# A change to a kernel

A Trainium2 kernel in raw Bass. Each change is traced through the code before it is run; then its result is given, and at the end why.

## The inputs

From the reference program:

~~~python
kernel_name = 'mk_gnn_resnorm_d4_gnn_r8_a44f54'
~~~

The reference program's inputs, by name, type and shape:

~~~text
x: float32 [6250, 128]
src: int32 [206250]
dst: int32 [206250]
edge_attr_64: float32 [206250, 64]
L0_gnn_W1: float32 [320, 128]
L0_gnn_b1: float32 [128]
L0_gnn_W2: float32 [128, 128]
L0_gnn_b2: float32 [128]
L0_gnn_U1: float32 [256, 128]
L0_gnn_c1: float32 [128]
L0_gnn_U2: float32 [128, 128]
L0_gnn_c2: float32 [128]
L0_gnn_gamma: float32 [128]
L0_gnn_beta: float32 [128]
L1_gnn_W: float32 [128, 128]
L1_gnn_att_src: float32 [4, 32]
L1_gnn_att_dst: float32 [4, 32]
L1_gnn_gat_bias: float32 [128]
L1_gnn_skip_W: float32 [128, 128]
L1_gnn_skip_b: float32 [128]
L1_gnn_ln_g: float32 [128]
L1_gnn_ln_b: float32 [128]
L2_gnn_W_src: float32 [128, 128]
L2_gnn_b_src: float32 [128]
L2_gnn_W_dst: float32 [128, 128]
L2_gnn_b_dst: float32 [128]
L2_gnn_W_val: float32 [128, 128]
L2_gnn_b_val: float32 [128]
L2_gnn_attn_l: float32 [4, 32]
L2_gnn_attn_r: float32 [4, 32]
L3_gnn_W: float32 [128, 128]
L3_gnn_att_src: float32 [8, 16]
L3_gnn_att_dst: float32 [8, 16]
L3_gnn_bias: float32 [128]
L3_gnn_gamma: float32 [128]
L3_gnn_beta: float32 [128]
~~~

## The kernel

This version passes the check below. Parts that the changes do not touch are left out, as marked.

~~~python
import concourse.bass as bass
from concourse import mybir
from contextlib import ExitStack
def gnn_program(nc, A, out):
    fp32 = mybir.dt.float32
    i32 = mybir.dt.int32
    ALU = mybir.AluOpType
    ACT = mybir.ActivationFunctionType
    AX = mybir.AxisListType
    P = 128
    N = out.shape[0]
    ED = A["edge_attr_64"].shape[0]
    K = A["src"].shape[2]
    CH = A["src"].shape[0]
    TILES = K * CH
    PAIRS = CH // 2
    GR = -(-K // 2)
    NP = A["x_cols"].shape[1]
    Q = 4
    BLK = Q * P
    NS = NP // BLK
    H, F = 8, 16
    FW = F + 1
    MW = H * FW
    SW = MW + H
    RW = SW + H
    JH = H * K
# ... lines 28 to 31 left out
    BATCH = [(0, 4), (4, 8), (8, 12), (12, K)]
    HALF = 8
# ... lines 34 to 41 left out
    with ctx:
        def sb(name, shape, dt=fp32):
            return ctx.enter_context(nc.sbuf_tensor(name, shape, dt))
# ... lines 45 to 54 left out
        rows = [dram("rows0", (NP, P))] + [dram(f"rows{l}", (NBLK * P, SW)) for l in (1, 2, 3)]
# ... lines 56 to 58 left out
        joins_all = dram("joins_all", (CH, JOIN))
        rel_all = dram("rel_all", (CH, K * P))
        acc = sb("acc", [P, NB + 2, SW])
        xT = sb("xT", [P, NP])
        G = sb("G", [P, 2, K, SW])
        msg = sb("msg", [P, 2, K, SW])
# ... lines 65 to 67 left out
        jtab = sb("jtab", [1, CH * GR], i32)
# ... lines 69 to 79 left out
        adz = part(GR * (JH + K - 1)).rearrange("p (g c) -> p g c", g=GR)
# ... lines 81 to 106 left out
        own_rows = part(3 * Q * MW).rearrange("p (r q n) -> p r q n", r=3, q=Q)
# ... lines 108 to 112 left out
        def ring(flat, at, count, width=BLK):
            return flat[:, at:at + count * width].rearrange("p (r n) -> p r n", r=count)
        lent = slice(NP - K * P, NP)
        spread = [[membT, second if l else xT[:, lent].rearrange("p (k n) -> p k n", k=K)] for l in range(4)]
# ... lines 117 to 121 left out
        assert 2 * Q * RW + 3 * BLK <= 2 * K * SW and 5 * BLK <= 2 * K * P and 3 * BLK <= K * P
# ... lines 123 to 135 left out
        iota = sb("iota", [P, P])
        number = sb("partition_numbers", [P, 1])
# ... lines 138 to 159 left out
        t_int = acc_flat[0:CH, 0:TE].bitcast(i32)
        t_flt = acc_flat[0:CH, TE:2 * TE]
        t_marks = acc_flat[0:CH, 2 * TE:2 * TE + 3 * K * P].rearrange("p (m n) -> p m n", m=3)
# ... lines 163 to 165 left out
        t_join = acc_flat[0:CH, TJ:TJ + JOIN]
        t_small = acc_flat[0:CH, TJ + JOIN:TJ + JOIN + 8 * S1].rearrange("p (m k) -> p m k", m=8)
# ... lines 168 to 173 left out
        b1rep = scratch[:, SO + 7 * P:SO + 8 * P]
        t_bias = scratch[0:1, SO + 8 * P:SO + 8 * P + 3 * RW].rearrange("p (l n) -> p l n", l=3)
        assert SO + 8 * P + 3 * RW <= 2 * K * SW
        assert TW + P <= (NB + 2) * SW
        ps = ctx.enter_context(nc.psum_tensor("ps", [P, 8, BLK], fp32))
        ps_sum = [ps[:, 2 + g // 3, (g % 3) * SW:(g % 3 + 1) * SW] for g in range(GR)]
        ps_pre = [ps[:, 0, :], ps[:, 1, :], ps[:, 5, :], ps[:, 6, :]]
        ps_sc = [ps[:, b, 0:P] for b in range(2)]
        ps_fac = ps[:, 6, 3 * P:3 * P + 2 * H]
        ps_run = ps[0:1, 6, 0:2 * H * S1]
# ... lines 184 to 191 stand in the diff
        n_weighed, n_y_rows, f_relu_rows = ps[:, 0:2, :], ps[:, 6:8, :], ps[:, 4:6, :]
        loaded = sem("inputs_loaded")
        first_loaded = sem("first_inputs_loaded")
        x_loaded = [sem(f"features_loaded{k}") for k in range(4)]
        row0_stored = [sem(f"first_rows_stored{k}") for k in range(4)]
        gather_paced = sem("gather_paced")
        built = sem("constants_built")
        cleared = sem("weights_cleared")
        targets_in = sem("targets_loaded")
        step = sem("vector_setup_step")
# ... lines 202 to 207 left out
        iota_kept = sem("counts_kept")
# ... lines 209 to 213 left out
        memb_ready = chunk_sem("membership_ready")
# ... lines 215 to 218 left out
        messages = chunk_sem("messages_ready")
        summed = [chunk_sem(f"window_sums_of_part{p}_ready") for p in range(3)]
        added = [chunk_sem(f"window_sums_added{g}") for g in range(GR)]
# ... lines 222 to 236 left out
        fac_out, fac_spread, fac_used = (chunk_sem(f"factor_{w}") for w in ("turned", "spread", "applied"))
        max_first, max_ready, softened = chunk_sem("maxima_with_carry"), chunk_sem("maxima_ready"), chunk_sem("scores_softened")
        diff_ready, wgt_ready, wgt_turned = chunk_sem("differences_ready"), chunk_sem("weights_ready"), chunk_sem("weights_turned")
        maxf_ready, maxf_turned, maxf_kept = (chunk_sem(f"first_maxima_{w}") for w in ("ready", "turned", "kept"))
# ... lines 241 to 259 left out
        CHUNK_ROWS = [slice(0, CH // 16 * 16), slice(CH // 16 * 16, CH)]
# ... lines 261 to 282 left out
        def past(l, c):
            return 2 + CH * l + c
        def gpast(l, c):
            return 2 + CH * (l - 1) + c
        @block.sync
        def _(sp):
# ... lines 289 to 294 left out
            for k in range(4):
                d = slice(XP[k] * BLK, XP[k + 1] * BLK)
                load(xT[:, d], A["x_cols"][:, d], x_loaded[k])
                if k == 0:
                    load(b1rep, A["L0_gnn_b1"].rearrange("(o n) -> o n", o=1).to_broadcast([P, P]), first_loaded)
# ... lines 300 to 309 left out
            for counter in counters:
                sp.sem_inc(counter, 1)
# ... lines 312 to 330 left out
            for k, name in enumerate(REP):
                load(reps[:, k, :], A[name].rearrange("(o n) -> o n", o=1).to_broadcast([P, P]))
            load(t_skip, A["L1_gnn_skip_b"].rearrange("(o n) -> o n", o=1).to_broadcast([P, P]))
            sp.wait_ge(cleared, 1)
            for k, name in enumerate(("L1_gnn_W", "L2_gnn_W_val", "L3_gnn_W")):
                load(wext[:, k, 0:MW].rearrange("p (h f) -> p h f", h=H)[:, :, 0:F],
                     A[name].rearrange("p (h f) -> p h f", h=H))
            load(t_bias[:, 1, 0:MW].rearrange("p (h f) -> p h f", h=H)[:, :, 0:F],
# ... lines 339 to 349 left out
            def spread_targets(l, c, b):
                sp.dma_start(spread[l][b].rearrange("p k n -> p (k n)"),
                             rel_all[bass.ds(c, 1), :].to_broadcast([P, K * P])).then_inc(spread_in[b], 16)
            def load_marks(l, c, b):
                sp.dma_start(marks[0:JH, b, :], marks_all[bass.ds(c * K, K), :].unsqueeze(0)
                             .to_broadcast([H, K, 3 * P])).then_inc(marks_loaded[b], 16)
                sp.dma_start(join[0:1, b, :], joins_all[bass.ds(c, 1), :]).then_inc(marks_loaded[b], 16)
            def edges(l, c, b, h, last=False):
                if last:
                    return
                if l == 0:
                    sp.wait_ge(pre_ready[3], past(0, c))
                    spread_targets(l, c + 2, b)
                    load_edge_features(c + 2, b)
                sp.wait_ge(gathered[l // 2][b], 16 * K * (PAIRS * (l % 2) + h + 1))
                load_indices(l, c + 2, b)
                if l:
                    sp.wait_ge(dst_done, gpast(l, c))
                    spread_targets(l, c + 2, b)
                    sp.wait_ge(max_ready, gpast(l, c))
                    sp.wait_ge(maxf_ready, gpast(l, c))
                    sp.wait_ge(carry_ready, gpast(l, c))
                    load_marks(l, c + 2, b)
            def load_rows(l, s):
# ... lines 374 to 384 left out
                if l == 1:
                    sp.dma_start(own_rows[:, r, 0:n, :],
                                 rows[1][d, 0:MW].rearrange("(q p) c -> p q c", p=P)).then_inc(own_in[r], 16)
# ... lines 388 to 393 left out
            def store_table(l, s):
# ... lines 395 to 397 left out
                sp.dma_start(rows[l + 1][s * BLK:s * BLK + n * P, :].rearrange("(q p) c -> p q c", p=P),
                             tab[:, r, 0:n, 0:SW]).then_inc(stored[r], 16)
            def node_stage(l):
                sp.wait_ge(summed[2], past(l, CH - 1))
# ... lines 402 to 429 left out
            for l in range(4):
# ... lines 431 to 437 left out
                edges(l, 0, 0, 0)
                with sp.Fori(0, PAIRS - 2) as i:
                    edges(l, 2 * i + 1, 1, i)
                    edges(l, 2 * i + 2, 0, i + 1)
                edges(l, CH - 3, 1, PAIRS - 2)
                if l == 0:
                    sp.wait_ge(pre_ready[3], past(0, CH - 1))
# ... lines 445 to 458 left out
        def _(pool):
            nc.gpsimd.memset(ones[:, :], 1.0).then_inc(built, 1)
            nc.gpsimd.iota(iota[:, :], [[1, P]], base=0, channel_multiplier=0,
                           allow_small_or_imprecise_dtypes=True).then_inc(built, 1)
            nc.gpsimd.iota(number[:, :], [[0, 1]], base=0, channel_multiplier=1,
# ... lines 464 to 467 left out
            nc.gpsimd.memset(t_bias[:, :, 0:MW].rearrange("p l (h f) -> p l h f", h=H)[:, :, :, F], 1.0).then_inc(built, 1)
            pool.wait_ge(built, 5)
            pool.sem_inc(cleared, 1)
# ... lines 471 to 479 left out
                                    base=0, pattern=[[-2 * F, H // 2], [0, 2]], channel_multiplier=1).then_inc(built, 1)
            pool.wait_ge(built, 9)
            nc.gpsimd.affine_select(out=head4[:, :].rearrange("p (a b) -> p a b", b=2), in_=head4[:, :]
                                    .rearrange("p (a b) -> p a b", b=2), compare_op=ALU.is_ge, fill=0.0,
                                    base=2 * F - 1, pattern=[[2 * F, H // 2], [0, 2]],
                                    channel_multiplier=-1).then_inc(built, 1)
            nc.gpsimd.memset(minus_half[:, :], -0.5).then_inc(built, 1)
            def edges(l, c, b, h, early=False):
                pool.wait_ge(idx_loaded[b], 16 * (PAIRS * l + h + 1))
# ... lines 489 to 494 stand in the diff
                        bass.IndirectOffsetOnAxis(idx[:, b, t:t + 1], 0)).then_inc(gathered[l // 2][b], 16)
            def base_rows(l, s):
                g = NS * l + s
                n, x = QN[s], g % 3
                pool.wait_ge(x_in[x], 16 * (ring_uses(g, 3) + 1))
                if s >= 2:
                    pool.wait_ge(n_var[0], g - 1)
                if l == 0:
                    nc.gpsimd.tensor_tensor(rowsof(s_base[:, g % 2, 0:n * P]), rowsof(s_x[:, x, 0:n * P]),
                                            reps[:, 2, :].unsqueeze(1).to_broadcast([P, n, P]), ALU.add).then_inc(n_base, 1)
                else:
                    pool.wait_ge(own_in[x], 16 * (len([k for k in range(NS, g) if k % 3 == x]) + 1))
                    pool.wait_ge(n_sel, 1 if s < PART else 2)
                    nc.gpsimd.tensor_tensor(
                        s_base[:, g % 2, 0:n * P].rearrange("p (q h f) -> p q h f", q=n, h=H),
                        own_rows[:, x, 0:n, :].rearrange("p q (h f) -> p q h f", h=H)[:, :, :, 0:F],
                        shares(0, s).unsqueeze(3).to_broadcast([P, n, H, F]), ALU.mult).then_inc(n_base, 1)
            def residual_rows(l, s):
# ... lines 513 to 518 left out
                nc.gpsimd.tensor_tensor(rowsof(s_xb[:, x, 0:n * P]), rowsof(s_x[:, x, 0:n * P]),
                                        reps[:, 4 + l, :].unsqueeze(1).to_broadcast([P, n, P]), ALU.add).then_inc(n_xb, 1)
# ... lines 521 to 542 left out
            for l in range(4):
                if l:
                    pool.wait_ge(summed[2], past(l - 1, CH - 1))
# ... lines 546 to 553 left out
                for b in range(2):
                    edges(l, b, b, 0, early=True)
                with pool.Fori(0, PAIRS - 1) as i:
                    for b in range(2):
                        edges(l, 2 * i + 2 + b, b, i + 1)
# ... lines 559 to 568 left out
        def _(pe):
            mm = nc.tensor.matmul
            pe.wait_ge(first_loaded, 16 * 3)
            for s in range(NS):
# ... lines 573 to 576 left out
                for q in range(Q):
                    n = s * BLK + q * P
                    last = mm(ps[:, s % 2, q * P:(q + 1) * P], xT[:, n:n + P], w1[:, 0, :], start=True, stop=True)
                last.then_inc(row0_out, 1)
            for j in range(NBLK + 1):
# ... lines 582 to 584 left out
                last = mm(ps[:, 6 + k % 2, (j % 4) * P:(j % 4 + 1) * P], xT[:, P * j:P * (j + 1)], w1[:, 1, :],
                          start=True, stop=True)
                if j % 4 == 3 or j == NBLK:
                    last.then_inc(btab_out, 1)
            def late_setup():
                pe.wait_ge(loaded, 16 * N_LOADS)
                pe.wait_ge(step, STEP_ATT)
                for k, w in enumerate((0, 0, 1, 2, 3, 3)):
                    mm(ps[:, 7, k * H:(k + 1) * H], wT[:, w, :], atts[:, k, :], start=True, stop=True)
                mm(ps[0:1, 7, 48:56], col("L2_gnn_b_src"), atts[:, 2, :], start=True, stop=True)
                mm(ps[0:1, 7, 56:64], col("L2_gnn_b_dst"), atts[:, 3, :], start=True, stop=True)
                mm(ps[0:1, 7, 64:192], col("L0_gnn_b2"), u1[:, 1, :], start=True, stop=True)
                mm(ps[:, 7, 192:320], w2t, u1[:, 1, :], start=True, stop=True).then_inc(setup_pe, 1)
                pe.wait_ge(setup_copied, 1)
# ... lines 599 to 608 stand in the diff
                              msg[:, b, k, 0:width], start=k % 2 == 0, stop=k % 2 == 1 or k == K - 1)
                    for p in range(3):
                        if k + 1 == PARTED[p][1]:
                            last.then_inc(summed[p], 1)
            def window_numbers(c):
                return nc.values_load_multi_w_load_instructions(
                    jtab[0:1, bass.ds(c * GR, GR)], engines=(pe.engine,), min_val=0, max_val=NB - 1,
                    skip_runtime_bounds_check_because="targets are node numbers")[1]
            def pre(c, b, j, win):
                pe.wait_ge(pre_added[j], past(0, c - 1))
                for k in range(*BATCH[j]):
                    o = ps_pre[j][:, (k - BATCH[j][0]) * P:(k - BATCH[j][0] + 1) * P]
                    mm(o, spread[0][b][:, k, :], btab[:, bass.ds(win[k // 2], 1), :].rearrange("p o f -> p (o f)"),
                       start=True, stop=False)
                    h = k // HALF
                    last = mm(o, ef[:, b, (k - h * HALF) * P:(k - h * HALF + 1) * P], w1e[:, h, :], start=False, stop=True)
                last.then_inc(pre_ready[j], 1)
            def preactivations(c, b, h):
                win = window_numbers(c)
                pe.wait_ge(ef_loaded[b], 32 * (h + 1))
                pe.wait_ge(spread_ready, past(0, c))
                for j in range(4):
                    pre(c, b, j, win)
# ... lines 632 to 638 stand in the diff
                    pe.wait_ge(spread_ready, past(l, c))
                    pe.wait_ge(sc_copied, gpast(l, c - 2))
                for k in range(k0, k1):
                    last = mm(ps_sc[b][0:JH, :], adz[:, k // 2, K - 1 - k:K - 1 - k + JH], spread[l][b][:, k, :],
# ... lines 643 to 657 stand in the diff
                    last = mm(ps_col[0:JH, w:w + 1], carry[0:1, w * JH:(w + 1) * JH], ones[0:1, 0:1],
                              start=True, stop=True)
                last.then_inc(carry_out, 1)
                if l == 1:
                    pe.wait_ge(maxf_ready, gpast(l, c))
# ... lines 663 to 682 stand in the diff
                    pe.wait_ge(n_aggT_in, s)
                for q in range(QN[s]):
                    last = nc.tensor.transpose(n_aggT[:, q * P:(q + 1) * P], acc[:, 2 * (Q * s + q) + 1, 0:P], ident[:, :])
                last.then_inc(n_aggT_out, 1)
            def hidden_products(s):
                d = cols_of(s)
                n = QN[s] * P
                if d.stop > lent.start:
                    pe.wait_ge(features_back, 16)
                if s:
# ... lines 693 to 699 left out
            def update(l, s):
# ... lines 701 to 705 left out
                for q in range(QN[s]):
                    f = slice(q * P, (q + 1) * P)
                    if l == 0:
                        last = mm(n_update[:, f], s_hid[:, s % 2, f], u2[:, :], start=True, stop=True)
                    else:
                        mm(n_update[:, f], xT[:, s * BLK + q * P:s * BLK + (q + 1) * P], wsk[:, :],
                           start=True, stop=False)
                        last = mm(n_update[:, f], ones[0:1, :], reps[0:1, 3, :], start=False, stop=True)
                last.then_inc(n_upd, 1)
            def turn_rows(l, s):
# ... lines 716 to 719 left out
                for q in range(QN[s]):
                    f = slice(q * P, (q + 1) * P)
                    last = nc.tensor.transpose(n_turned[:, f], s_new[:, g % 3, f], ident[:, :])
                last.then_inc(n_newT, 1)
            def table_products(l, s):
# ... lines 725 to 728 left out
                for q in range(QN[s]):
                    n = s * BLK + q * P
                    last = mm(n_tab[q // 2][:, (q % 2) * RW:(q % 2 + 1) * RW], xT[:, n:n + P], wext[:, l, :],
                              start=True, stop=True)
                last.then_inc(n_tab_out, 1)
# ... lines 734 to 752 left out
                        turn_rows(l, s)
            for l in range(4):
                if l:
                    pe.wait_ge(added[GR - 1], past(l - 1, CH - 1))
                    node_stage(l - 1)
                    pe.wait_ge(n_tab_in, NS * l)
                else:
                    pe.wait_ge(btab_ready, NBLK // 4 + 1)
                    late_setup()
                if l:
# ... lines 763 to 773 stand in the diff
                    pe.wait_ge(b_in, s)
                for q in range(QN[s]):
                    last = nc.tensor.transpose(n_turned[:, q * P:(q + 1) * P], s_t[:, s % 2, q * P:(q + 1) * P],
                                               ident[:, :])
                last.then_inc(n_newT, 1)
            for s in range(NS):
                pe.wait_ge(f_res, s + 1)
                if s >= 2:
                    pe.wait_ge(n_xnew, OUTER + s - 1)
                for q in range(QN[s]):
                    last = nc.tensor.transpose(ps[:, s % 2, q * P:(q + 1) * P], s_t[:, s % 2, q * P:(q + 1) * P],
                                               ident[:, :])
                last.then_inc(n_newT, 1)
        @block.scalar
        def _(act):
# ... lines 789 to 794 left out
            for k in range(NBLK // 4 + 1):
# ... lines 796 to 798 left out
                src = ps[:, 6 + k % 2, :].rearrange("p (j f) -> p j f", j=4)
# ... lines 800 to 803 left out
            def window_numbers(c):
                return nc.values_load_multi_w_load_instructions(
                    jtab[0:1, bass.ds(c * GR, GR)], engines=(act.engine,), min_val=0, max_val=NB - 1,
                    skip_runtime_bounds_check_because="targets are node numbers")[1]
            def pad_scores(l, c):
                win = window_numbers(c)
                act.wait_ge(dst_done, gpast(l, c - 1))
                for g in range(GR):
                    last = copy(adz[:, g, K - 1:K - 1 + JH].rearrange("p (h k) -> p h k", k=K)[:, :, 0],
                                adt[:, bass.ds(win[g] + 1, 1), :].rearrange("p o h -> p (o h)"))
                last.then_inc(adz_ready, 1)
            def relu(c, b, j):
                act.wait_ge(pre_added[j], past(0, c))
# ... lines 817 to 821 left out
            def attention(l, c, b, h, ahead=True):
                act.wait_ge(gathered[l // 2][b], 16 * K * (PAIRS * (l % 2) + h + 1))
                copy(sflat[:, :].rearrange("p (h k) -> p h k", h=H),
                     G[:, b, :, MW:SW].rearrange("p k h -> p h k")).then_inc(sc_kept, 1)
                if ahead:
                    pad_scores(l, c + 1)
                act.wait_ge(seg_fwd, gpast(l, c))
                copy(pair_sm[0:JH, 0:P], ps_sc[b][0:JH, :]).then_inc(sc_copied, 1)
                act.wait_ge(fac_diff, gpast(l, c))
                nc.scalar.activation(factor[0:1, 2 * H:3 * H], factor[0:1, 2 * H:3 * H], ACT.Exp).then_inc(fac_exp, 1)
                if l == 1:
                    act.wait_ge(maxf_turned, gpast(l, c))
                    copy(msg[:, b, :, MW:SW].rearrange("p k h -> p h k"),
                         ps_max.rearrange("p (h k) -> p h k", h=H)).then_inc(maxf_kept, 1)
                act.wait_ge(diff_ready, gpast(l, c))
                nc.scalar.activation(wgt[0:JH, :], diff[0:JH, :], ACT.Exp).then_inc(wgt_ready, 1)
            def edges(l, c, b, h, ahead=True):
                if l == 0:
                    mlp(c, b)
                else:
                    attention(l, c, b, h, ahead)
            def normalise(dst, src, k, r, n, signal):
                for q in range(n):
                    f = slice(q * P, (q + 1) * P)
                    last = nc.scalar.activation(dst[:, f], src[:, f], ACT.Identity, bias=shift[:, k, r, q:q + 1],
                                                scale=rstd[:, k, r, q:q + 1])
                last.then_inc(signal, 1)
# ... lines 849 to 879 left out
            def keep_scores(l, s):
# ... lines 881 to 883 left out
                ad = tab[:, g % 2, 0:n, SW:RW]
                if l == 0:
                    copy(own_src[:, s * Q:s * Q + n, :], tab[:, g % 2, 0:n, MW:SW])
# ... lines 887 to 921 left out
            for l in range(4):
                if l:
                    act.wait_ge(added[GR - 1], past(l - 1, CH - 1))
# ... lines 925 to 929 left out
                edges(l, 0, 0, 0)
                with act.Fori(0, PAIRS - 1) as i:
                    edges(l, 2 * i + 1, 1, i)
                    edges(l, 2 * i + 2, 0, i + 1)
                edges(l, CH - 1, 1, PAIRS - 1, ahead=False)
# ... lines 935 to 946 left out
            def last_rows(s):
# ... lines 948 to 951 left out
                normalise(s_new[:, g % 3, :], ps[:, s % 2, :], 0, s % 2, QN[s], n_xnew)
# ... lines 953 to 960 left out
        def _(dve):
# ... lines 962 to 971 left out
            def first_rows(s):
                dve.wait_ge(row0_out, s + 1)
                if s >= 4:
                    dve.wait_ge(row0_stored[s % 4], 16 * (s // 4))
                tt(rowsof(scratch[:, (s % 4) * BLK:(s % 4 + 1) * BLK]), rowsof(ps[:, s % 2, :]),
                   b1rep.unsqueeze(1).to_broadcast([P, Q, P]), ALU.add).then_inc(row0_ready, 1)
            dve.wait_ge(first_loaded, 16 * 3)
            for s in range(NS):
                first_rows(s)
            dve.wait_ge(targets_in, 16 * 3)
            link(ts(jtab[0:1, :].rearrange("p (c g) -> p c g", c=CH),
# ... lines 983 to 997 stand in the diff
                                               (head4, "L2_gnn_attn_r"), (head8, "L3_gnn_att_src"), (head8, "L3_gnn_att_dst"))):
                    o = ts(atts[:, k, :], m[:, :], col(name), None, ALU.mult)
                link(tt(reps[:, 3, :], reps[:, 3, :], t_skip, ALU.add))
            def tables():
                link(nc.vector.tensor_copy(t_flt, t_int))
                by_tile = t_flt[:, 1:TE].rearrange("p (k n) -> p k n", k=K)
                m3 = t_marks[:, :, :]
                tt(m3[:, 0, 1:K * P], t_flt[:, 2:TE], t_flt[:, 1:TE - 1], ALU.not_equal)
                tt(m3[:, 1, :].rearrange("p (k n) -> p k n", k=K), by_tile, by_tile[:, :, 0:1].to_broadcast([CH, K, P]),
                   ALU.not_equal)
                tt(m3[:, 2, :].rearrange("p (k n) -> p k n", k=K), by_tile, by_tile[:, :, P - 1:P].to_broadcast([CH, K, P]),
# ... lines 1009 to 1011 left out
                first, last = by_tile[:, :, 0], by_tile[:, :, P - 1]
# ... lines 1013 to 1017 left out
                tt(single, first, last, ALU.is_equal)
                link(tt(cont[:, 1:K], first[:, 1:K], last[:, 0:K - 1], ALU.is_equal))
# ... lines 1020 to 1027 left out
                for k, (dst, src) in enumerate(((fwd[:, :, 1:S1], both), (bwd[:, :, 0:K], back), (c_in, cont), (c_back, nxt))):
                    o = ts(dst, src.unsqueeze(1).to_broadcast([CH, H, K]), 1.0, BIG, ALU.subtract, ALU.mult)
# ... lines 1030 to 1033 left out
            def extend_weights():
                dve.wait_ge(setup_pe, 1)
                nc.vector.tensor_copy(wext[:, :, MW:RW], ps[:, 7, 0:6 * H].rearrange("p (l n) -> p l n", l=3))
                nc.vector.tensor_copy(t_bias[:, 1, MW:RW], ps[0:1, 7, 48:64])
                nc.vector.tensor_copy(b2_u1[0:1, :], ps[0:1, 7, 64:192])
                nc.vector.tensor_copy(w2u[:, :], ps[:, 7, 192:320]).then_inc(setup_copied, 1)
                dve.wait_ge(setup_pe, 2)
                nc.vector.tensor_copy(biasrep[:, :, :].rearrange("p l n -> p (l n)"), ps[:, 7, 0:3 * RW]).then_inc(setup_copied, 1)
            def window_numbers(c):
                return nc.values_load_multi_w_load_instructions(
                    jtab[0:1, bass.ds(c * GR, GR)], engines=(dve.engine,), min_val=0, max_val=NB - 1,
# ... lines 1045 to 1048 left out
            def rescale(l, c, win):
                dve.wait_ge(fac_spread, gpast(l, c))
                two = acc[:, bass.ds(win[0], 2), :]
                dve.wait_ge(added[GR - 1], past(l, c - 1))
                if l == 1:
                    tt(two[:, :, MW:SW], two[:, :, MW:SW], fspread[:, H:2 * H].unsqueeze(1).to_broadcast([P, 2, H]), ALU.mult)
                a = two[:, :, 0:MW].rearrange("p w (h c) -> p w h c", h=H)
                tt(a, a, fspread[:, 0:H].unsqueeze(1).unsqueeze(3).to_broadcast([P, 2, H, FW]), ALU.mult).then_inc(fac_used, 1)
            def add_sums(l, c, win, g0, g1):
                width = (P + 1, SW, MW, MW)[l]
                for g in range(g0, g1):
                    if g == 0 and l:
                        dve.wait_ge(fac_used, gpast(l, c))
                    else:
                        dve.wait_ge(added[g - 1], past(l, c) if g else past(l, c - 1))
                    a = acc[:, bass.ds(win[g] + 1, 1), 0:width].rearrange("p o n -> p (o n)")
                    tt(a, a, ps_sum[g][:, 0:width], ALU.add).then_inc(added[g], 1)
            def mlp(c, b, h, prev=True, ahead=True):
                if ahead:
                    spread_membership(0, 1 - b, h + b)
                if prev:
                    win = window_numbers(c - 1)
                dve.wait_ge(gathered[0][b], 16 * K * (h + 1))
                for j in range(4):
                    k0, k1 = BATCH[j]
                    dve.wait_ge(pre_ready[j], past(0, c))
                    o = tt(msg[:, b, k0:k1, 0:P], G[:, b, k0:k1, 0:P],
                           ps_pre[j][:, 0:(k1 - k0) * P].rearrange("p (k f) -> p k f", k=k1 - k0),
                           ALU.add)
                    o.then_inc(pre_added[j], 1)
                dve.wait_ge(pre_added[3], past(0, c))
                dve.sem_inc(messages, 1)
                if prev:
                    dve.wait_ge(summed[2], past(0, c - 1))
                    add_sums(0, c - 1, win, 0, GR)
                if ahead:
                    make_membership(0, c + 1, 1 - b)
            def hk(a):
# ... lines 1087 to 1105 stand in the diff
                dve.wait_ge(sc_ready, gpast(l, c))
                scan(sm, brk, ps_sc[b][0:JH, :], -BIG, ALU.add, ALU.max).then_inc(seg_fwd, 1)
# ... lines 1108 to 1116 stand in the diff
                dve.wait_ge(seg_all, gpast(l, c))
                scan(fwd, join[0:1, b, 0:HS], ps_run[:, 0:HS], -BIG, ALU.add, ALU.max).then_inc(run_fwd, 1)
                scan(bwd[:, ::-1], join[0:1, b, HS:2 * HS][:, ::-1], ps_run[:, HS:2 * HS][:, ::-1], -BIG,
                     ALU.add, ALU.max).then_inc(run_back, 1)
                dve.wait_ge(run_fwd, gpast(l, c))
                dve.wait_ge(run_back, gpast(l, c))
                nc.vector.tensor_copy(hk(ps_run[:, 0:HS])[:, :, 0], hk(fwd)[:, :, K]).then_inc(run_kept, 1)
                both = runs[0:1, 0:2 * (HS + 1)].rearrange("p (w n) -> p w n", w=2)[:, :, 0:HS]
                both = both.rearrange("p w (h k) -> p w h k", h=H)[:, :, :, 0:K]
                tt(carry[0:1, :].rearrange("p (w h k) -> p w h k", w=2, h=H), both,
                   join[0:1, b, 2 * HS:JOIN].rearrange("p (w h k) -> p w h k", w=2, h=H), ALU.add).then_inc(carry_ready, 1)
                dve.wait_ge(carry_ready, gpast(l, c))
                if prev:
                    dve.wait_ge(fac_spread, gpast(l, c - 1))
                c0 = hk(carry[0:1, 0:JH])[:, :, 0]
                nc.vector.tensor_copy(factor[0:1, 0:H], c0).then_inc(fac_max, 1)
                tt(factor[0:1, H:2 * H], c0, hk(bwd)[:, :, 0], ALU.max).then_inc(fac_raw, 1)
                dve.wait_ge(fac_max, gpast(l, c))
                dve.wait_ge(fac_raw, gpast(l, c))
                f2 = factor[0:1, 0:2 * H]
# ... lines 1137 to 1142 stand in the diff
                dve.wait_ge(max_first, gpast(l, c))
                stt(top, nl, ps_col[0:JH, 1:2], top, ALU.add, ALU.max).then_inc(max_ready, 1)
                dve.wait_ge(max_ready, gpast(l, c))
                if l == 1:
                    stt(maxf[0:JH, :], brk, -1.0 / BIG, top, ALU.mult, ALU.mult).then_inc(maxf_ready, 1)
                    dve.wait_ge(maxf_ready, gpast(l, c))
                else:
                    dve.sem_inc(maxf_ready, 1)
                dve.wait_ge(sc_copied, gpast(l, c))
                both = pair_sm[0:JH, :]
                stt(both, both, SLOPE, both, ALU.mult, ALU.max).then_inc(softened, 1)
                dve.wait_ge(softened, gpast(l, c))
# ... lines 1155 to 1168 stand in the diff
                else:
                    attention(l, c, b, h, prev, ahead)
            def finish_edges(l):
                win = window_numbers(CH - 1)
                if l:
                    keep_factor(l, CH - 1)
                    rescale(l, CH - 1, win)
                dve.wait_ge(summed[0], past(l, CH - 1))
                add_sums(l, CH - 1, win, 0, 3)
                dve.wait_ge(summed[2], past(l, CH - 1))
                add_sums(l, CH - 1, win, 3, GR)
                dve.wait_ge(added[GR - 1], past(l, CH - 1))
# ... lines 1181 to 1199 left out
            def all_sums(dst, a, j0, j1, step=1):
                def cols_at(p0, p1, i):
                    v = acc[p0:p1, 2 * j0 + i:2 * j1 + i - 1:2, :]
                    return v[:, :, a] if step == 1 else v[:, :, 0:MW].rearrange("p j (h f) -> p j h f", h=H)[:, :, :, a]
# ... lines 1204 to 1212 left out
            def counts_of_all():
                nc.vector.memset(adt[0:64, 2 * NBLK:2 * NBLK + 1, :], 0.0)
                number, inverse, some = (counts[:, m, :] for m in range(3))
                all_sums(number, P, 0, NBLK)
                then(ts(inverse, number, 1.0, None, ALU.max))
                then(nc.vector.reciprocal(inverse, inverse))
                tt(some, number, inverse, ALU.mult).then_inc(n_counts, 1)
            def own_scores(part):
# ... lines 1221 to 1226 left out
                all_sums(by_head(e1), slice(MW, SW), j0, j1)
# ... lines 1228 to 1232 left out
                tt(sel[:, :, d], em[:, 0:2, d], em[:, 2:3, d].to_broadcast([P, 2, n]), ALU.subtract).then_inc(n_dm, 1)
            def own_shares(part):
# ... lines 1235 to 1242 left out
                o = tt(sel[:, :, d], sel[:, :, d], zsum[:, d].unsqueeze(1).to_broadcast([P, 2, n]), ALU.mult)
# ... lines 1244 to 1254 left out
            def weighed(e, w, dst=None):
                n = w.shape[1]
                f = of_heads(e)
                return tt(f if dst is None else dst, f, w.unsqueeze(3).to_broadcast([P, n, H, F]), ALU.mult)
# ... lines 1259 to 1262 left out
            def means(s):
                e = both_halves(s, 0, P)
                inv = counts[:, 1, s * Q:s * Q + QN[s]].unsqueeze(2).to_broadcast([P, QN[s], P])
                tt(e, e, inv, ALU.mult).then_inc(n_agg, 1)
            def shared_sums(s):
                g = NS + s
                weighed(both_halves(s, 0, MW), shares(1, s), wide(n_weighed[:, g % 2, 0:QN[s] * P], QN[s])).then_inc(n_agg, 1)
# ... lines 1270 to 1282 left out
            def residual(l, s):
# ... lines 1284 to 1288 left out
                if l < 2:
                    dve.wait_ge(n_y, g + 1)
                    then(tt(rowsof(y), rowsof(y), reps[:, l, :].unsqueeze(1).to_broadcast([P, n, P]), ALU.mult))
# ... lines 1292 to 1300 left out
            def value_sums(s):
                g = NS * 2 + s
                weighed(both_halves(s, 0, MW), weights_of(s), wide(n_weighed[:, g % 2, 0:QN[s] * P], QN[s])).then_inc(n_agg, 1)
            def table(l, s):
# ... lines 1305 to 1310 left out
                for h in range(-(-n // 2)):
                    m = min(2, n - 2 * h)
                    o = tt(tab[:, r, 2 * h:2 * h + m, :], n_tab[h][:, 0:m * RW].rearrange("p (q n) -> p q n", q=m),
                           biasrep[:, l, :].unsqueeze(1).to_broadcast([P, m, RW]), ALU.add)
# ... lines 1315 to 1361 left out
            for l in range(4):
# ... lines 1363 to 1368 left out
                if l == 0:
                    tables()
                    dve.wait_ge(loaded, 16 * N_LOADS)
                    late_setup()
                    assert done[0] == STEP_ATT, done
                    extend_weights()
                    for k in range(4):
                        dve.wait_ge(row0_stored[k], 16 * len(range(k, NS, 4)))
                    link(nc.vector.memset(msg[:, :, :, P:P + 1], 1.0))
                    dve.wait_ge(built, N_BUILT)
# ... lines 1379 to 1386 stand in the diff
                    make_membership(0, 0, 0)
                    edges(l, 0, 0, 0, prev=False)
                    dve.wait_ge(tables_in, 16 * 8)
                nc.vector.memset(acc[:, :, :], 0.0).then_inc(acc_clear, 1)
                dve.wait_ge(acc_clear, l + 1)
                if l:
                    edges(l, 0, 0, 0, prev=False)
                with dve.Fori(0, PAIRS - 1) as i:
                    edges(l, 2 * i + 1, 1, i)
                    edges(l, 2 * i + 2, 0, i + 1)
                edges(l, CH - 1, 1, PAIRS - 1, ahead=False)
                finish_edges(l)
            inverse_weights(1e-16, 1e-30, 0)
            for t in SLOTS:
# ... lines 1401 to 1403 left out
                if s is not None:
                    if s >= 2:
                        dve.wait_ge(n_newT, OUTER + s - 1)
                    weighed(both_halves(s, 0, MW), weights_of(s),
# ... lines 1408 to 1419 left out
            for t in SLOTS:
                s = at(t, 0)
                if s is not None:
                    dve.wait_ge(n_newT, OUTER + NS + s + 1)
                    moments(ps[:, s % 2, :], 0, s % 2, QN[s], n_var[0])
# ... lines 1425 to 1438 left out
def kernel(**inputs):
# ... lines 1440 to 1442 left out
    P, K = 128, 13
    a = {k: np.ascontiguousarray(v) for k, v in inputs.items()}
    n = a["x"].shape[0]
    edges = a["src"].shape[0]
    chunks = -(-edges // (P * K))
    pad = chunks * P * K - edges
# ... lines 1449 to 1465 left out
    before = np.concatenate([np.full((1, 1), -1, rows.dtype), rows[:-1, -1:]])
# ... lines 1467 to 1477 left out
~~~

## The check

Each version is built for the chip and then run in the instruction-level simulator with its race detector on. The run must end, and the outputs must be finite and agree with the reference within bounds. A version can fail by a data race, a semaphore race, a deadlock, NaN or inf, wrong values, a read of memory that it has not written, or a refusal by the build. The simulator fills memory that was never written with NaN and refuses most reads of bytes that still belong to an earlier tile. The race detector takes semaphore waits and drains, with what follows from them, as order. Queue order serves between TensorE's matmuls and transposes, except in the row-tile case below; on another engine it does not order a compute instruction's write after an earlier compute instruction's read, whatever the distance. It also counts as data races, when nothing orders them, two engines on one PSUM bank and 32-partition quadrant, reads included; two matmuls from different row tiles of one tiling mode into one bank and quadrant; and two Pool instructions in which different Q7 cores both read or both write the same 16 partitions, the cores being counted from each operand's start partition. A wait on an engine's compute instruction covers its earlier compute instructions. Most reads of SBUF or PSUM bytes last written under another tensor's name are refused, padding included.

## Change 1, to the kernel above

~~~diff
--- before.py
+++ after.py
@@ -184,8 +184,8 @@
         ps_col = ps[:, 6, 2 * P:2 * P + 2]
         ps_wgt = ps[:, 7, 0:JH]
         ps_max = ps[:, 7, P:P + JH]
-        ps_iota = ps[:, 7, 3 * P:4 * P]
-        ps_number = ps[:, 7, 2 * P:2 * P + 1]
+        ps_iota = [ps[:, 5 if l else 7, 3 * P:4 * P] for l in range(4)]
+        ps_number = [ps[:, 5 if l else 7, 2 * P:2 * P + 1] for l in range(4)]
         n_aggT, n_hidden, n_update, n_turned = (ps[:, k, :] for k in range(4))
         n_tab = [ps[:, 4 + k, 0:2 * RW] for k in range(2)]
         n_some = ps[0:NBLK, 4, 0:P]
@@ -489,6 +489,12 @@
                 if not early:
                     pool.wait_ge(messages, past(l, c - 2))
                 pool.sem_inc(gather_paced, 1)
+                if not early:
+                    if l == 0:
+                        pool.wait_ge(summed[0], past(l, c - 2))
+                    else:
+                        pool.wait_ge(summed[2], past(l, c - 3))
+                    pool.sem_inc(gather_paced, 1)
                 for t in range(K):
                     nc.gpsimd.indirect_dma_start(
                         G[:, b, t, 0:rows[l].shape[1]], None, rows[l],
@@ -599,10 +605,16 @@
                 mm(ps[:, 7, 0:3 * RW], ones[0:1, :], t_bias.rearrange("p l n -> p (l n)"),
                    start=True, stop=True).then_inc(setup_pe, 1)
                 pe.wait_ge(setup_copied, 2)
-            def sums(l, c, b, width, parts):
-                pe.wait_ge(memb_ready, past(l, c))
-                pe.wait_ge(added[GR - 1], past(l, c - 1))
-                for k in range(K):
+            def sums(l, c, b, k0=0, k1=K):
+                width = (P + 1, SW, MW, MW)[l]
+                if k0 == 0:
+                    pe.wait_ge(memb_ready, past(l, c))
+                    pe.wait_ge(added[GR - 1], past(l, c - 1))
+                    if l:
+                        pe.wait_ge(messages, past(l, c))
+                    if l == 1:
+                        pe.wait_ge(maxf_kept, gpast(l, c))
+                for k in range(k0, k1):
                     if l == 0 and k in (0, 4, 8, 12):
                         pe.wait_ge(hidden[k // 4], past(0, c))
                     last = mm(ps_sum[k // 2][:, 0:width], memb[:, b, k * P:(k + 1) * P],
@@ -632,7 +644,7 @@
             def mlp(c, b, h, ahead=True):
                 if ahead:
                     preactivations(c + 1, 1 - b, h + b)
-                sums(0, c, b, P + 1, None)
+                sums(0, c, b)
             def target_scores(l, c, b, k0, k1):
                 if k0 == 0:
                     pe.wait_ge(adz_ready, gpast(l, c))
@@ -643,15 +655,19 @@
                               start=k == 0, stop=False)
                 if k1 == K:
                     last.then_inc(dst_done, 1)
-            def attention(l, c, b, ahead=True):
+            def attention(l, c, b, prev=True, ahead=True):
                 pe.wait_ge(sc_kept, gpast(l, c))
                 mm(ps_sc[b][0:JH, :], sflat[:, :], ident[:, :], start=False, stop=True).then_inc(sc_ready, 1)
+                if prev:
+                    sums(l, c - 1, 1 - b, 0, 4)
                 pe.wait_ge(seg_all, gpast(l, c))
                 for w, e, s in ((0, P - 1, 1), (1, 0, 0)):
                     last = mm(ps_run[:, w * H * S1:(w + 1) * H * S1].rearrange("p (h k) -> p h k", h=H)[:, :, s:s + K],
                               segm[0:JH, e:e + 1], ident[0:JH, 0:JH].rearrange("p (h k) -> p h k", h=H),
                               start=True, stop=True)
                 last.then_inc(ends_out, 1)
+                if prev:
+                    sums(l, c - 1, 1 - b, 4, 6)
                 pe.wait_ge(run_kept, gpast(l, c))
                 pe.wait_ge(carry_ready, gpast(l, c))
                 for w in range(2):
@@ -663,20 +679,18 @@
                     nc.tensor.transpose(ps_max, maxf[0:JH, :], ident[0:JH, 0:JH]).then_inc(maxf_turned, 1)
                 pe.wait_ge(wgt_ready, gpast(l, c))
                 nc.tensor.transpose(ps_wgt, wgt[0:JH, :], ident[0:JH, 0:JH]).then_inc(wgt_turned, 1)
-                if ahead:
-                    target_scores(l, c + 1, 1 - b, 0, K)
                 pe.wait_ge(memb_ready, past(l, c))
                 pe.wait_ge(fac_less, gpast(l, c))
                 mm(ps_fac, memb[0:1, b, 0:P], factor[0:1, 2 * H:4 * H], start=True, stop=True).then_inc(fac_out, 1)
-                pe.wait_ge(messages, past(l, c))
-                if l == 1:
-                    pe.wait_ge(maxf_kept, gpast(l, c))
-                sums(l, c, b, SW if l == 1 else MW, None)
-            def edges(l, c, b, h, ahead=True):
+                if prev:
+                    sums(l, c - 1, 1 - b, 6, K)
+                if ahead:
+                    target_scores(l, c + 1, 1 - b, 0, K)
+            def edges(l, c, b, h, prev=True, ahead=True):
                 if l == 0:
                     mlp(c, b, h, ahead)
                 else:
-                    attention(l, c, b, ahead)
+                    attention(l, c, b, prev, ahead)
             def turn_means(s):
                 pe.wait_ge(n_agg, s + 1)
                 if s:
@@ -763,11 +777,13 @@
                     target_scores(l, 0, 0, 0, K)
                 else:
                     preactivations(0, 0, 0)
-                edges(l, 0, 0, 0)
+                edges(l, 0, 0, 0, prev=False)
                 with pe.Fori(0, PAIRS - 1) as i:
                     edges(l, 2 * i + 1, 1, i)
                     edges(l, 2 * i + 2, 0, i + 1)
                 edges(l, CH - 1, 1, PAIRS - 1, ahead=False)
+                if l:
+                    sums(l, CH - 1, 1)
             for s in range(NS):
                 pe.wait_ge(b_feat, s + 1)
                 if s:
@@ -983,15 +999,16 @@
                     t_dst[0:1, :].rearrange("p (c k) -> p c k", c=CH)[:, :, 0:K:2], 6, None, ALU.arith_shift_right))
             link(ts(t_dst, t_dst, P - 1, None, ALU.bitwise_and))
             link(nc.vector.tensor_copy(rel[:, :], t_dst))
-            def make_membership(l, c, b):
-                for p in range(3):
+            def make_membership(l, c, b, parts=(0, 1, 2)):
+                for p in parts:
                     k0, k1 = PARTED[p]
                     n = k1 - k0
                     r = rel[:, bass.ds(c * K + k0, n)].unsqueeze(2).to_broadcast([P, n, P])
-                    w = ps_iota.unsqueeze(1).to_broadcast([P, n, P])
+                    w = ps_iota[l].unsqueeze(1).to_broadcast([P, n, P])
                     dve.wait_ge(summed[p], past(l, c - 2))
                     last = tt(memb[:, b, k0 * P:k1 * P].rearrange("p (k n) -> p k n", k=n), r, w, ALU.is_equal)
-                last.then_inc(memb_ready, 1)
+                if 2 in parts:
+                    last.then_inc(memb_ready, 1)
             def late_setup():
                 dve.wait_ge(built, N_BUILT)
                 for k, (m, name) in enumerate(((head4, "L1_gnn_att_src"), (head4, "L1_gnn_att_dst"), (head4, "L2_gnn_attn_l"),
@@ -1087,19 +1104,15 @@
                 return a.rearrange("p (h k) -> p h k", h=H)
             def spread_membership(l, b, h):
                 dve.wait_ge(spread_in[b], 16 * (PAIRS * l + h + 1))
-                tt(spread[l][b][:, :, :], spread[l][b][:, :, :], ps_number.unsqueeze(2).to_broadcast([P, K, P]),
+                tt(spread[l][b][:, :, :], spread[l][b][:, :, :], ps_number[l].unsqueeze(2).to_broadcast([P, K, P]),
                    ALU.is_equal).then_inc(spread_ready, 1)
             def attention(l, c, b, h, prev=True, ahead=True):
                 if prev:
                     win = window_numbers(c - 1)
                 if ahead:
                     spread_membership(l, 1 - b, h + b)
-                make_membership(l, c, b)
                 if prev:
                     keep_factor(l, c - 1)
-                    rescale(l, c - 1, win)
-                    dve.wait_ge(summed[0], past(l, c - 1))
-                    add_sums(l, c - 1, win, 0, 3)
                 brk, nf, nl = (marks[0:JH, b, m * P:(m + 1) * P] for m in range(3))
                 sm = segm[0:JH, :]
                 dve.wait_ge(marks_loaded[b], 32 * (PAIRS * (l - 1) + h + 1))
@@ -1108,9 +1121,7 @@
                 dve.wait_ge(seg_fwd, gpast(l, c))
                 body = segm[0:JH, 0:P - 1][:, ::-1]
                 scan(body, marks[0:JH, b, 1:P][:, ::-1], body, segm[0:JH, P - 1:P], ALU.add, ALU.max).then_inc(seg_all, 1)
-                if prev:
-                    dve.wait_ge(summed[1], past(l, c - 1))
-                    add_sums(l, c - 1, win, 3, 4)
+                make_membership(l, c, b, (0,))
                 HS = H * S1
                 fwd, bwd = runs[0:1, 0:HS], runs[0:1, HS:2 * HS]
                 dve.wait_ge(ends_out, gpast(l, c))
@@ -1137,6 +1148,7 @@
                 stt(f2, f2, SLOPE, f2, ALU.mult, ALU.max).then_inc(fac_soft, 1)
                 dve.wait_ge(fac_soft, gpast(l, c))
                 tt(factor[0:1, 2 * H:3 * H], factor[0:1, 0:H], factor[0:1, H:2 * H], ALU.subtract).then_inc(fac_diff, 1)
+                make_membership(l, c, b, (1,))
                 top = pair_sm[0:JH, P:2 * P]
                 dve.wait_ge(carry_out, gpast(l, c))
                 stt(top, nf, ps_col[0:JH, 0:1], sm, ALU.add, ALU.max).then_inc(max_first, 1)
@@ -1155,14 +1167,16 @@
                 tt(diff[0:JH, :], pair_sm[0:JH, 0:P], top, ALU.subtract).then_inc(diff_ready, 1)
                 dve.wait_ge(fac_exp, gpast(l, c))
                 ts(factor[0:1, 2 * H:3 * H], factor[0:1, 2 * H:3 * H], 1.0, None, ALU.subtract).then_inc(fac_less, 1)
-                if prev:
-                    dve.wait_ge(summed[2], past(l, c - 1))
-                    add_sums(l, c - 1, win, 4, GR)
+                make_membership(l, c, b, (2,))
                 dve.wait_ge(wgt_turned, gpast(l, c))
                 tt(msg[:, b, :, 0:MW].rearrange("p k (h f) -> p k h f", h=H),
                    G[:, b, :, 0:MW].rearrange("p k (h f) -> p k h f", h=H),
                    ps_wgt.rearrange("p (h k) -> p k h", h=H).unsqueeze(3).to_broadcast([P, K, H, FW]),
                    ALU.mult).then_inc(messages, 1)
+                if prev:
+                    rescale(l, c - 1, win)
+                    dve.wait_ge(summed[2], past(l, c - 1))
+                    add_sums(l, c - 1, win, 0, GR)
             def edges(l, c, b, h, prev=True, ahead=True):
                 if l == 0:
                     mlp(c, b, h, prev, ahead)
@@ -1379,8 +1393,8 @@
                     dve.wait_ge(btab_ready, NBLK // 4 + 1)
                 else:
                     dve.wait_ge(n_adt, NS * l)
-                nc.vector.tensor_copy(ps_iota, iota[:, :]).then_inc(iota_kept, 1)
-                nc.vector.tensor_copy(ps_number, number[:, 0:1]).then_inc(iota_kept, 1)
+                nc.vector.tensor_copy(ps_iota[l], iota[:, :]).then_inc(iota_kept, 1)
+                nc.vector.tensor_copy(ps_number[l], number[:, 0:1]).then_inc(iota_kept, 1)
                 dve.wait_ge(iota_kept, 2 * (l + 1))
                 spread_membership(l, 0, 0)
                 if l == 0:
~~~

### Trace

1. Hunks in order.
   - `ps_iota`, `ps_number` become lists per layer: bank 7 for l=0, bank 5 otherwise.
   - Pool `edges`: a second wait (`summed[0]` or `summed[2]`) and a second `gather_paced` increment.
   - PE `sums`: takes `k0, k1`; absorbs the `messages` and `maxf_kept` waits and the width.
   - PE `mlp`: call form only.
   - PE `attention`: sums of chunk c-1 in pieces 0–4, 4–6, 6–13; `target_scores` goes last.
   - PE driver: `prev=False` at c=0, a trailing `sums(l, CH - 1, 1)`.
   - DVE `make_membership`: takes `parts`; `memb_ready` rises only with part 2.
   - DVE `attention`: membership in three places; `rescale` and all `add_sums` after `messages`.
   - DVE driver: copies into `ps_iota[l]`, `ps_number[l]`.

2. Bank 5. MW=8·17=136, SW=144, RW=152. `ps_sum` uses banks 2+g//3 for g=0..6, so 2, 3, 4. `ps_sc` is in 0 and 1; `ps_run`, `ps_col`, `ps_fac` in 6; `ps_wgt`, `ps_max` in 7. `ps_pre[2]` is in bank 5 but serves l=0 only, where the lists keep bank 7. Thus in l≥1 the printed edge phase touches bank 5 from DVE alone, while PE is free to transpose into bank 7.

3. Does the bank 5 copy overlap node-stage data? `n_tab[1]` covers columns 0..303 of bank 5, and `ps_number[l]` is column 256. DVE reads `n_tab` in `table`, and DVE queue order does not protect its later write. `dve.wait_ge(n_adt, NS * l)` stands before both copies. The body that raises `n_adt` is left out; the visible `keep_scores` copies from `tab`, which `table` writes from `n_tab`, so a count of all slabs implies that those reads ended. In the other direction, PE writes `n_tab` again only after `added[GR - 1]` of chunk CH-1, which follows every membership read. `iota_kept` at 2(l+1) is waited before the first read. The shapes [P,128] and [P,1] are unchanged.

4. Pool pacing. For l≥1, c=2 waits `summed[2]` at past(l,-1), the previous layer's end, already true. At a middle c=6 it waits chunk 3, whose sums run in PE `attention(4)`; that needs gathers only through chunk 4, and gather 6 already waits for `messages(4)`. For l=0, `summed[0]` of c-2 comes from PE `mlp(c-2)`, whose preceding `preactivations(c-1)` waits `pre_added` of c-2, edge features and spread, not gather c. No cycle. No printed line waits on `gather_paced`; uses in left-out lines cannot be judged.

5. Can PE and DVE block one another? Trace l=1, c=0. PE gives `sc_ready(0)`; DVE scans, makes part 0, computes carry and factor, makes parts 1 and 2, and PE transposes `wgt`. DVE part 2 precedes its wait for `wgt_turned`, and PE waits `memb_ready` after that transpose, so both advance. `target_scores(1)` then runs, with `adz_ready(1)` produced early in ACT `attention(0)` and `spread_ready(1)` produced at DVE's start.
   At c=1 PE issues `sc_ready(1)`, then `sums(0,0..4)`: `memb_ready(0)`, `messages(0)`, `maxf_kept(0)` are done and `added` of past(l,-1) is old. At the end DVE has `messages(1)`, `rescale(0)`, `summed[2]` of chunk 0, then the adds.
   At c=6 `sums(5)` needs `added(4)`, which DVE produces at the end of `attention(5)`, after `summed[2]` of 4 from PE `attention(5)`. That piece depends only on `fac_less(5)`, available earlier. DVE's membership 6 needs sums 4, finished. At the last chunk PE sums CH-2 inside, then CH-1 after the loop with b=1, the parity of CH-1. `finish_edges` waits for those sums. The chain is acyclic.

6. Is `memb` overwritten early? Chunk c writes `memb[b]`; its last readers are sums c-2 and `ps_fac` of c-2. Each part waits `summed[p]` of c-2, and PE issued that `fac_out` in an earlier iteration, so the wait covers it. `PARTED` itself is left out; the waits follow the same boundaries as the writes. `memb_ready` on part 2 covers earlier DVE instructions by the check's rule.

7. Are `msg` and G safe with sums delayed? DVE writes `msg[b]` for c after part 2 waited `summed[2]` of c-2. ACT writes the MW:SW columns for l=1 after `maxf_turned(c)`, a PE instruction following all sums of c-2 from iteration c-1. G is not read by sums; `messages(c-2)` still precedes the refill.

8. `fspread` and `factor`. `keep_factor(c-1)` overwrites `fspread` at the start of `attention(c)`, while `rescale(c-2)` now ran at the end of the previous attention. Could that same-engine write race the read? `add_sums` with g==0 and l waits `fac_used` of c-2 before its add, and thus before `keep_factor`. Closed. `ps_fac` for c is written only after `fac_less(c)`, later in DVE order than `keep_factor(c-1)`; `factor` overwrites still wait `fac_spread(c-1)`.

9. PSUM sums. Each window is a pair, k even starting and k odd stopping; k=12 stands alone. Cuts at 4 and 6 split no pair. The Trainium skill's PSUM page says a starting matmul clears bits across its whole bank, not data, and here earlier pairs in a bank are already closed. DVE reads banks 2–4 only after all of `summed[2]`, and the next sums wait `added[GR - 1]`. In `finish_edges` the early add after `summed[0]` touches g=0..2, bank 2, while PE goes on through banks 3 and 4; membership of part 0 through k=5 is implied by that use.
   The open `ps_sc` group lies in bank 0 or 1, untouched by sums. Its overwrite waits `sc_copied` of c-1, following `seg_fwd`.

10. Arithmetic order: acc is scaled by the factor of c-1, then receives the sums of c-1, as before; the wait on `added[GR - 1]` of c-2 inside `rescale` keeps the recurrence. Width remains 129, 144, 136, 136 by layer.

11. Weighing: no printed line leads to a failure. The riskiest new access is `ps_number[l]` over `n_tab[1]` in bank 5, closed by `dve.wait_ge(n_adt, NS * l)`, with residual doubt in the left-out producer. The pipelined `fspread` is closed by `fac_used`. The forecast is a pass.

Verdict before the run: it passes the check (chance of passing: 80 in 100).

### Result

The version passed the check.

## Why change 1 passed

A near version failed with a data race:

~~~text
PsumBankConflict: PSUM bank conflict (core 0): DVE READ(ps) and the earlier PE WRITE(ps) both use PSUM bank 7, partitions 0-31, and nothing orders them: the earlier instruction is PE instruction #5204 and engine DVE is only synchronized with PE instructions through #5203.
Prior Instruction I-3019 :  PE Matmult wait:S[first_maxima_ready]>=2 out=[dt.float32@ps_set+3712:[[4096, 128], [1, 104]]] in=[dt.float32@ident_set:[[128, 104], [1, 104]], dt.float32@shared_set+4470:[[14592, 104], [1, 128]]] start_tensor_calc=True stop_tensor_calc=True is_transpose=True tile_size=(128, 128) tile_position=(0, 0)  update:S[first_maxima_turned]++1
[cut]
~~~

From that version to this one:

~~~diff
--- before.py
+++ after.py
@@ -185,6 +185,6 @@
         ps_wgt = ps[:, 7, 0:JH]
         ps_max = ps[:, 7, P:P + JH]
-        ps_iota = ps[:, 7, 3 * P:4 * P]
-        ps_number = ps[:, 7, 2 * P:2 * P + 1]
+        ps_iota = [ps[:, 5 if l else 7, 3 * P:4 * P] for l in range(4)]
+        ps_number = [ps[:, 5 if l else 7, 2 * P:2 * P + 1] for l in range(4)]
         n_aggT, n_hidden, n_update, n_turned = (ps[:, k, :] for k in range(4))
         n_tab = [ps[:, 4 + k, 0:2 * RW] for k in range(2)]
@@ -1005,5 +1005,5 @@
                     n = k1 - k0
                     r = rel[:, bass.ds(c * K + k0, n)].unsqueeze(2).to_broadcast([P, n, P])
-                    w = ps_iota.unsqueeze(1).to_broadcast([P, n, P])
+                    w = ps_iota[l].unsqueeze(1).to_broadcast([P, n, P])
                     dve.wait_ge(summed[p], past(l, c - 2))
                     last = tt(memb[:, b, k0 * P:k1 * P].rearrange("p (k n) -> p k n", k=n), r, w, ALU.is_equal)
@@ -1105,5 +1105,5 @@
             def spread_membership(l, b, h):
                 dve.wait_ge(spread_in[b], 16 * (PAIRS * l + h + 1))
-                tt(spread[l][b][:, :, :], spread[l][b][:, :, :], ps_number.unsqueeze(2).to_broadcast([P, K, P]),
+                tt(spread[l][b][:, :, :], spread[l][b][:, :, :], ps_number[l].unsqueeze(2).to_broadcast([P, K, P]),
                    ALU.is_equal).then_inc(spread_ready, 1)
             def attention(l, c, b, h, prev=True, ahead=True):
@@ -1394,6 +1394,6 @@
                 else:
                     dve.wait_ge(n_adt, NS * l)
-                nc.vector.tensor_copy(ps_iota, iota[:, :]).then_inc(iota_kept, 1)
-                nc.vector.tensor_copy(ps_number, number[:, 0:1]).then_inc(iota_kept, 1)
+                nc.vector.tensor_copy(ps_iota[l], iota[:, :]).then_inc(iota_kept, 1)
+                nc.vector.tensor_copy(ps_number[l], number[:, 0:1]).then_inc(iota_kept, 1)
                 dve.wait_ge(iota_kept, 2 * (l + 1))
                 spread_membership(l, 0, 0)
~~~

The place where it could most easily have broken is PSUM bank 7 in layers 1 to 3. The change moves part 2, `make_membership(l, c, b, (2,))`, behind `maxf_ready` and `diff_ready` in DVE `attention`, where PE may be transposing into `ps_max` (layer 1) and `ps_wgt`, both in bank 7. Parts 0 and 1 come before DVE's `carry_out` wait, ahead of the chunk's transposes. Membership reads the iota operand from PSUM. What keeps it right is `ps_iota = [ps[:, 5 if l else 7, 3 * P:4 * P] for l in range(4)]`: for l≥1 the read goes to bank 5, which no printed edge-phase instruction of PE or ACT uses.

The near version kept `ps_iota` in bank 7. Its message names a PE transpose of `maxf` that raises `first_maxima_turned`, and a DVE read of `ps` in bank 7 that is ordered only through the PE instruction before it. The DVE instruction is cut, but the printed order leaves only the part 2 membership read: it follows DVE's `carry_out` wait and `maxf_ready` and precedes DVE's `wgt_turned` wait, and no other DVE instruction in that stretch reads bank 7. Different columns do not help: the checker, and the Trainium skill's PSUM page, count bank and 32-partition quadrant. That rule decides the case.

The before kernel made all membership at the start of `attention`, after `spread_membership`, with the earlier chunk's `wgt_turned` wait behind it in DVE order.

On a chip. No chip run of this version is shown, and a pass in the simulator leaves that open.

The trace in hindsight. Step 2 decided it: bank 5 is touched "from DVE alone" in the printed edge phase of l≥1, so membership can overlap PE's transposes in bank 7. Step 11 ranks the `n_tab[1]` overlap as riskiest; the near run shows the sharper risk was the bank 7 membership read, which step 2 had closed. One clause of step 5 is too narrow: the last piece of sums 4 does not depend "only on `fac_less(5)`", since PE first waits `wgt_ready(5)` and `memb_ready(5)` too; DVE's share of both precedes its wait on `summed[2]` of chunk 4, so the step's conclusion stands. Step 3 rests partly on the left-out raiser of `n_adt`, step 4 on unseen uses of `gather_paced`, step 6 on the left-out `PARTED`; the pass settles these doubts for the simulator.

To carry over. When a DVE read of a PSUM constant is moved to a later point in a pipeline, check every PE write and every ACT read or write to the same bank and quadrant, whatever its columns, between the waits on either side of the new place.
